# A change to a kernel

A Trainium2 kernel in raw Bass. Each change is traced through the code before it is run; then its result is given, and at the end why.

## The inputs

The reference program's inputs, by name, type and shape:

~~~text
L0_attn_x: float32 [16, 256, 128]
L0_attn_w_qkv: float32 [128, 384]
L0_attn_b_qkv: float32 [384]
L0_attn_w_fc: float32 [128, 128]
L0_attn_b_fc: float32 [128]
L0_ffn_gate_w: float32 [64, 128]
L0_ffn_gate_bias: float32 [64]
L0_ffn_Wg: float32 [64, 88, 128]
L0_ffn_Wu: float32 [64, 88, 128]
L0_ffn_Wd: float32 [64, 128, 88]
L0_ffn_Sg: float32 [176, 128]
L0_ffn_Su: float32 [176, 128]
L0_ffn_Sd: float32 [128, 176]
L0_c: float32 [16, 128]
L0_wmod: float32 [128, 768]
L1_attn_Wq: float32 [128, 128]
L1_attn_Wk: float32 [128, 128]
L1_attn_Wv: float32 [128, 128]
L1_attn_Wb: float32 [128, 16]
L1_attn_Wo: float32 [128, 128]
L1_attn_bo: float32 [128]
L1_ffn_router_w: float32 [128, 9]
L1_ffn_router_b: float32 [9]
L1_ffn_w1: float32 [8, 128, 512]
L1_ffn_w2: float32 [8, 512, 128]
L1_c: float32 [16, 128]
L1_wmod: float32 [128, 768]
~~~

## The kernel

This version passes the check below. Parts that the changes do not touch are left out, as marked.

~~~python
from contextlib import ExitStack
import numpy as np
import concourse.bass as bass
from concourse import mybir
F32 = mybir.dt.float32
BF16 = mybir.dt.bfloat16
F32R = mybir.dt.float32r
ALU = mybir.AluOpType
ACT = mybir.ActivationFunctionType
AX = mybir.AxisListType
P = 128
D = 128
BATCH, SEQ = 16, 256
TOK = BATCH * SEQ
TILES = TOK // P
HEADS, DEPTH = 16, 8
LN_EPS = 1e-5
BANK = 512
def ds(start, size):
    return bass.ds(start, size)
PARTS = 3
PAIRS = PARTS * PARTS
ROWS = PAIRS * DEPTH
ROWS_M = ROWS + PARTS
HALF = HEADS // 2
GROUP = 4
GROUPS = HEADS // GROUP
BUFS = 3
PEELED = 4
FIRST = -3
STACK_DMAS = 2
OUT_DMAS = 2 * PARTS
VW = 32
def attention(nc, T, x_fm, x_tm, mod):
# ... lines 35 to 38 left out
    with ExitStack() as ctx:
        def sb(name, shape, dt=F32):
            return ctx.enter_context(nc.sbuf_tensor(name, shape, dt))
        def sem(name):
            return ctx.enter_context(nc.semaphore(name))
# ... lines 44 to 63 left out
        bounce = nc.dram_tensor("qk_parts", [BUFS, 2, PARTS, PARTS, DEPTH, HEADS, SEQ], BF16, kind="Internal").ap()
        nbounce = nc.dram_tensor("max_parts", [BUFS, 2, PARTS, HALF, SEQ], BF16, kind="Internal").ap()
        ps = T["psum"]
# ... lines 67 to 100 left out
        def live(k):
            return {
                "xn": 0 <= k + 3 < BATCH, "proj": 0 <= k + 2 < BATCH, "load": 0 <= k + 1 < BATCH, "p1": 0 <= k < BATCH,
                "p2": 0 <= k - 1 < BATCH, "tail": 0 <= k - 2 < BATCH,
            }
        def heads(g, part=None):
            first = GROUP * g + (GROUP // 2 if part == 1 else 0)
            return range(first, first + (GROUP if part is None else GROUP // 2))
        def run(eng, iteration):
            for n in range(FIRST, PEELED):
                iteration(n, n)
            with eng.Fori(0, (BATCH - 3 - PEELED) // BUFS) as i:
                for k in range(PEELED, PEELED + BUFS):
                    iteration(BUFS * i + k, k)
            for n in range(BATCH - 3, BATCH + 2):
                iteration(n, n)
        @block.tensor
        def _(pe):
            def transpose_negm(n, k, half, bank):
                pe.wait_ge(msplit, 5 * (2 * n + half + 1))
                for tt in range(2):
                    mm = pe.matmul(ps[0:PARTS * HALF, bank, SEQ + tt * P:SEQ + (tt + 1) * P],
                                   mpart[:, half, tt, :, :].rearrange("p i h -> p (i h)"), ident_bf[:], start=True, stop=True)
                return mm
            def scores(n, k, g, part=None):
                f = live(k)
                for h in heads(g, part):
# ... lines 128 to 137 left out
                    if f["p2"]:
                        m, j = n - 1, k - 1
                        if h % HALF == 0:
                            pe.wait_ge(nrows_in[h // HALF], 16 * (m + 1))
                        if j > 0 or h >= 2:
                            pe.wait_ge(exp_done, HEADS * m + h - 1)
                        for st in range(2):
# ... lines 145 to 161 left out
            def iteration(n, k):
# ... lines 163 to 171 left out
                scores(n, k, 0, 0)
                if f["p1"] or f["p2"]:
                    if f["p1"]:
                        if k >= 3:
# ... lines 176 to 187 left out
                if f["tail"]:
# ... lines 189 to 192 left out
                    if f["proj"]:
                        pe.wait_ge(qk_ready, n + 3)
                    if f["p1"] or f["p2"]:
                        pe.wait_ge(v_ready, n + 1)
                        pe.wait_ge(nrow_ready, 2 * n)
# ... lines 198 to 204 left out
                scores(n, k, 2, 0)
                if f["p1"] or f["xn"]:
                    if f["tail"]:
                        pe.wait_ge(a_ready, n - 1)
# ... lines 209 to 234 left out
        def _(dve):
            def maxima(n, k, g):
                if not live(k)["p1"]:
                    return
                for h in range(GROUP * g, GROUP * (g + 1)):
                    dve.wait_ge(p1_done, HEADS * n + h + 1)
                    if h == 0 and k >= 2:
                        dve.wait_ge(vn_done, n)
                    nc.vector.tensor_reduce(negm[:, k % BUFS, h // HALF, h % HALF, :],
                                            ps[:, P1[h % 2], :].rearrange("p (t s) -> p t s", t=2),
                                            AX.X, ALU.max, negate=True).then_inc(max_done, 1)
            def split_maxima(n, k, half):
# ... lines 247 to 251 left out
                if k >= 1:
                    dve.wait_ge(vn_done, n + 1) if half else dve.wait_ge(xt_done, n + 3)
                dve.wait_ge(max_done, HEADS * n + HALF * (half + 1))
                nc.vector.tensor_copy(to(0), whole).then_inc(msplit, 1)
# ... lines 256 to 304 left out
        def _(act):
            def exps(n, k, g, part=None):
                for h in heads(g, part):
                    act.wait_ge(p2_done, HEADS * n + h + 1)
                    if h % GROUP == 0 and (k > 0 or g >= 2):
                        act.wait_ge(pv_done, GROUPS * n + g - 1)
                    nc.scalar.activation(pt[:, h % (2 * GROUP), :, :].rearrange("p s t -> p (s t)"), ps[:, P2[h % 2], :],
                                         ACT.Exp, scale=float(1.0 / np.sqrt(np.float32(DEPTH)))).then_inc(exp_done, 1)
            def cut(n, k, i):
                if i == 0:
                    act.wait_ge(qk_ready, n + 3)
                    if k >= -1:
                        act.wait_ge(part_out, 16 * OUT_DMAS * (n + 2))
                else:
                    act.wait_ge(rest_ready, 2 * (n + 2) + i)
                nc.scalar.activation(part[:, i, :], (qk, rest, rest2)[i][:], ACT.Copy).then_inc(part_ready, 1)
            def iteration(n, k):
# ... lines 322 to 324 left out
                if f["p2"]:
                    exps(n - 1, k - 1, 0, 0)
                if f["p1"] or f["p2"]:
                    act.wait_ge(vn_done, n + 1)
                if f["p1"]:
# ... lines 330 to 352 left out
                if f["p2"]:
                    exps(n - 1, k - 1, 2, 0)
                if f["p1"] or f["xn"]:
                    act.wait_ge(xt_done, n + 4)
                    if f["xn"]:
# ... lines 358 to 384 left out
            def move_rows(n, k, half):
                pool.wait_ge(nrow_ready, 2 * n + half + 1)
                pool.sem_inc(rows_turn, 1)
                pool.dma_start(nbounce[k % BUFS, half].rearrange("i h t -> (i h) t"), npart[:]).then_inc(nrows_out, 16)
                pool.wait_ge(nrows_out, 16 * (2 * n + half + 1))
                pool.sem_inc(rows_turn, 1)
                pool.dma_start(qs[ROWS:ROWS_M, k % BUFS, HALF * half:HALF * (half + 1), :], nbounce[k % BUFS, half])\
                    .then_inc(nrows_in[half], 16)
            def iteration(n, k):
                f = live(k)
                if f["p2"]:
                    move_rows(n - 1, k - 1, 1)
                if f["p1"]:
                    move_rows(n, k, 0)
                if f["tail"]:
                    b = n - 2
                    pool.wait_ge(upd_ready, n - 1)
                    cols = x_fm[:, ds(b * SEQ, SEQ)]
                    nc.gpsimd.tensor_tensor(cols, cols, upd[:], ALU.add).then_inc(x_added, 1)
# ... lines 404 to 413 left out
            def held(name, x):
                if isinstance(x, int):
                    return x
                r = sp.alloc_register(name)
                sp.reg_mov(r, x)
                return sp.snap(r)
            def load_stack(buf, stack, q):
                sp.dma_start(stack[0:ROWS, buf, :, :], bounce[buf, q].rearrange("b a d h t -> (b a d) h t")).then_inc(stacked, 16)
# ... lines 422 to 445 left out
MODS = 6
def setup(nc, T, A):
    with ExitStack() as ctx:
        def sb(name, shape, dt=F32):
            return ctx.enter_context(nc.sbuf_tensor(name, shape, dt))
        def sem(name):
            return ctx.enter_context(nc.semaphore(name))
# ... lines 453 to 463 left out
        one = sb("su_one", [1, 1])
# ... lines 465 to 469 left out
        ps = T["psum"]
        x_in = sem("su_x_in")
        c_in = sem("su_c_in")
        w_loaded = sem("su_w_loaded")
        silu_done = sem("su_silu_done")
        mod_done = sem("su_mod_done")
        bias_done = sem("su_bias_done")
# ... lines 477 to 484 left out
        def _(sp):
            sp.dma_start(T["x_tm"][:], A["x_tm"]).then_inc(x_in, 16)
            sp.wait_ge(w_loaded, 16 * 10)
            sp.dma_start(T["x_fm"][:], A["x_fm"]).then_inc(T["x_fm_in"], 16)
            sp.dma_start(T["w_gu"][:, WG:WU], A["wg"]).then_inc(T["ffn0_loaded"], 16)
            sp.dma_start(T["w_gu"][:, WU:WD], A["wu"]).then_inc(T["ffn0_loaded"], 16)
            for name in EARLY_LOADS:
                sp.dma_start(T[name][:], A[name]).then_inc(T["ffn0_loaded"], 16)
        @block.gpsimd
        def _(pool):
            pool.memset(one[:], 1.0).then_inc(pool_done, 1)
            pool.memset(T["eps"][:], LN_EPS).then_inc(eps_set, 1)
        @block.scalar
        def _(act):
            act.dma_start(c_fm[:], A["c_fm"]).then_inc(c_in, 16)
            act.dma_start(wmod[:], A["wmod"]).then_inc(c_in, 16)
            for dst, src in ((w_in[:], A["w_qk"]), (b_in[:], A["b_qk"]), (rot[:], A["rot"]), (T["w_v"][:], A["w_v"]),
                             (T["w_fc"][:], A["w_fc"]), (T["bv_col"][:], A["b_v"]), (T["bfc_col"][:], A["b_fc"]),
                             (T["ident"][:], A["ident"]), (T["ident_bf"][:], A["ident_bf"]), (T["bo_col"][:], A["b_o"])):
                act.dma_start(dst, src).then_inc(w_loaded, 16)
            act.wait_ge(c_in, 32)
            nc.scalar.activation(cs[:], c_fm[:], ACT.Silu).then_inc(silu_done, 1)
            act.wait_ge(var_ready, 1)
            act.wait_ge(eps_set, 1)
            nc.scalar.activation(dm[:], var[:], ACT.Sqrt).then_inc(std_ready, 1)
        @block.tensor
        def _(pe):
            pe.wait_ge(silu_done, 1)
            for l in range(2):
                for m in range(MODS):
                    at = (l * MODS + m) * BATCH
                    mm = pe.matmul(ps[:, 0, at:at + BATCH], wmod[:, l, m * D:(m + 1) * D], cs[:, l, :], start=True, stop=True)
            mm.then_inc(mod_done, 1)
            pe.wait_ge(rot_ready, 1)
            pe.wait_ge(pool_done, 1)
            for c in range(2):
                mm = pe.matmul(ps[:, 1, c:c + 1], b_rot[:, c * P:(c + 1) * P], one[:], start=True, stop=True)
            mm.then_inc(bias_done, 1)
# ... lines 523 to 573 left out
CHUNK = 512
CHUNKS = TOK // CHUNK
CT = CHUNK // P
CB = CHUNK // SEQ
class LayerNorm:
    def __init__(self, nc, ctx, name, T, xc, hc, nt, bank, part):
        self.nc, self.T, self.xc, self.hc, self.part = nc, T, xc, hc, part
        self.ps = T["psum"][:, bank, :]
        sb = lambda n, s: ctx.enter_context(nc.sbuf_tensor(f"{name}_{n}", s, F32))
        self.st, self.mv, self.sd = sb("st", [P, CT, 6]), sb("mv", [P, CT, 2]), sb("sd", [P, CT])
        self.rs = self.sd
        self.nt = nt
        sem = lambda n: ctx.enter_context(nc.semaphore(f"{name}_{n}"))
# ... lines 587 to 593 left out
    def pe_x(self, pe):
        for t in range(CT):
            mm = pe.transpose(self.ps[:, t * P:(t + 1) * P], self.xc[:, t * P:(t + 1) * P], self.T["ident"][:])
        mm.then_inc(self.x_tm, 1)
    def dve_stats(self, dve, c):
        v = self.nc.vector
        dve.wait_ge(self.x_tm, c + 1)
        for t in range(CT):
            ins = v.bn_stats(self.st[:, t, :], self.ps[:, t * P:(t + 1) * P])
        ins.then_inc(self.mean, 1)
        dve.wait_ge(self.mean, 2 * c + 1)
        v.sem_inc(self.turn, 1)
        for t in range(CT):
            ins = v.bn_aggr(self.mv[:, t, :], self.st[:, t, :])
        ins.then_inc(self.mean, 1)
    def act_std(self, act, c):
        act.wait_ge(self.mean, 2 * c + 2)
        self.nc.scalar.activation(self.sd[:], self.mv[:, :, 1], ACT.Sqrt, bias=self.T["eps"][:, 0:1]).then_inc(self.std, 1)
    def dve_norm(self, dve, c):
        v = self.nc.vector
        dve.wait_ge(self.std, c + 1)
        v.reciprocal(self.rs[:], self.sd[:]).then_inc(self.norm, 1)
        dve.wait_ge(self.norm, 2 * c + 1)
        for t in range(CT):
            ins = v.tensor_scalar(self.nt[:, t, :], self.ps[:, t * P:(t + 1) * P], self.mv[:, t, 0:1], self.rs[:, t:t + 1],
                                  ALU.subtract, ALU.mult)
        ins.then_inc(self.norm, 1)
    def pe_n(self, pe, c):
        pe.wait_ge(self.norm, 2 * c + 2)
        for t in range(CT):
            mm = pe.transpose(self.ps[:, t * P:(t + 1) * P], self.nt[:, t, :], self.T["ident"][:])
        mm.then_inc(self.n_fm, 1)
    def act_h(self, act, c, chunk=None):
        act.wait_ge(self.n_fm, c + 1)
        for i in range(CB):
            b = CB * (c if chunk is None else chunk) + i
            ins = self.nc.scalar.activation(self.hc[:, i * SEQ:(i + 1) * SEQ], self.ps[:, i * SEQ:(i + 1) * SEQ], ACT.Identity,
                                            bias=self.T["shift"][:, self.part, ds(b, 1)],
                                            scale=self.T["scale1"][:, self.part, ds(b, 1)])
        ins.then_inc(self.h, 1)
def cols(t, c, size=CHUNK):
    return t[:, ds(c * size, size)]
class Steps:
    def __init__(self, eng, sem, base=0):
        self.eng, self.sem, self.base, self.n = eng, sem, base, 0
    def done(self, ins, wait=True):
        ins.then_inc(self.sem, 1)
        self.n += 1
        if wait:
            self.eng.wait_ge(self.sem, self.base + self.n)
EXPERTS, HIDDEN = 64, 88
EGROUPS, EPG = 8, 8
TOP_GROUPS = 4
ROUTED_SCALE = 2.5
EHALF = EXPERTS // 2
TAKEN = -1.0e30
UNMATCHED = -2.0e30
def route0(nc, T, A):
    x_fm, h_fm, ps = T["x_fm"], T["h_fm"], T["psum"]
    with ExitStack() as ctx:
        def sb(name, shape, dt=F32):
            return ctx.enter_context(nc.sbuf_tensor(name, shape, dt))
        def sem(name):
            return ctx.enter_context(nc.semaphore(name))
        xc, hc = sb("r0_xc", [P, 2, CHUNK]), sb("r0_hc", [P, 2, CHUNK])
        ln = [LayerNorm(nc, ctx, f"r0_ln{i}", T, xc[:, i, :], hc[:, i, :], sb(f"r0_nt{i}", [P, CT, D]), i, 1) for i in range(2)]
        LB = 6
        N = TILES * EXPERTS
# ... lines 662 to 665 left out
        G = TILES * EGROUPS
# ... lines 667 to 684 left out
        def has(k):
            return 0 <= k < CHUNKS
        pair = {}
        def nth(c, k):
            return c // 2 if isinstance(c, int) else pair["i"] + (k - 4) // 2
        def run(eng, step_):
            for c in range(4):
                step_(c, c)
            with eng.Fori(2, CHUNKS // 2) as i:
                pair["i"] = i
                for k in (4, 5):
                    step_(2 * i + k - 4, k)
            for c in range(CHUNKS, CHUNKS + 2):
                step_(c, c)
        @block.sync
        def _(sp):
            sp.dma_start(gate_w[:], A["gate_w"]).then_inc(loaded, 16)
            sp.dma_start(gate_b[:], A["gate_b"]).then_inc(loaded, 16)
            routed = ROUTED_TILES * D
            sp.dma_start(T["w_d"][:, 0:routed], A["wd"]).then_inc(T["ffn0_loaded"], 16)
            sp.dma_start(T["w_d"][0:SHARED_ROWS, routed:HT * D], A["sd"]).then_inc(T["ffn0_loaded"], 16)
            for c in range(CHUNKS):
                sp.wait_ge(tr_kept[c % 2], c // 2 + 1)
                sp.dma_start(cols(T["rw_dram"], c), cols(rw_fm, c)[0:EXPERTS]).then_inc(rw_out, 16)
            sp.wait_ge(rw_out, 16 * CHUNKS)
# ... lines 710 to 739 left out
            def step_(c, k):
                if has(k):
                    if k >= 2:
                        act.wait_ge(ln[k % 2].x_tm, nth(c, k))
                    nc.scalar.activation(xc[:, k % 2, :], cols(x_fm, c), ACT.Copy).then_inc(xc_ready, 1)
                if has(k - 1):
                    if k - 1 >= 2:
                        act.wait_ge(lg_done, c - 2)
                        act.wait_ge(h_kept, c - 2)
                    ln[(k - 1) % 2].act_h(act, nth(c - 1, k - 1), c - 1)
                if has(k):
                    ln[k % 2].act_std(act, nth(c, k))
# ... lines 752 to 762 left out
            def step_(c, k):
                if has(k - 1):
                    ln[(k - 1) % 2].dve_norm(dve, nth(c - 1, k - 1))
                if has(k):
                    ln[k % 2].dve_stats(dve, nth(c, k))
                if has(k - 2):
                    dve.wait_ge(ln[k % 2].h, nth(c - 2, k - 2) + 1)
                    v.tensor_copy(cols(h_fm, c - 2), hc[:, k % 2, :]).then_inc(h_kept, 1)
                    dve.wait_ge(lg_done, c - 1)
                    v.tensor_copy(lg[:, ds((c - 2) * CT * EXPERTS, CT * EXPERTS)], ps[:, LB + k % 2, 0:CT * EXPERTS]).then_inc(lg_kept, 1)
# ... lines 773 to 817 left out
ROUTED_TILES = EXPERTS * HIDDEN // P
SHARED_TILES, SHARED_ROWS = 2, HIDDEN
HT = ROUTED_TILES + SHARED_TILES
HALF_TILES = ROUTED_TILES // 2
LAG = 3
AHEAD = 3
HIDDEN_ALL = EXPERTS * HIDDEN + SHARED_TILES * SHARED_ROWS
KD = 2 * DEPTH
LT = SEQ // P
QKV1 = 3 * D + HEADS
DPFP_EPS = 1e-6
# ... lines 829 to 835 left out
SEL = HALF_TILES * P // 2
TOP1 = 2
EARLY_LOADS = ("wqkv", "wo", "wr", "b_r1", "sel1")
FFN0_LOADS = len(EARLY_LOADS) + 4
ROUTER_STEPS = 20
WG, WU, WD = 0, HIDDEN_ALL, 2 * HIDDEN_ALL
WEIGHTS = 2 * HIDDEN_ALL + HT * D
FREE_G = (HIDDEN_ALL - T1 * P) // P
W_SLOTS = 5
RB_SLOTS = 4
def owners(j):
    rows = range(P * j, P * (j + 1))
    return [(max(HIDDEN * e, rows[0]) - rows[0], min(HIDDEN * (e + 1), rows[-1] + 1) - rows[0], e)
            for e in range(rows[0] // HIDDEN, rows[-1] // HIDDEN + 1)]
def rb_loads(slot, j):
    return sum(len(owners(i)) for i in range(j) if i % RB_SLOTS == slot)
def slot_of(j):
    return j % 4 if j < HT - 10 else (j - (HT - 10)) % 5
def uses(slot, j):
    return sum(slot_of(i) == slot for i in range(j))
def w1_low(j):
    return WG + P * j
def w2_low(j):
    return WU + P * j
def w1_high(j):
    if j < FREE_G:
        return WG + P * (T1 + j)
    if j < 2 * FREE_G:
        return WU + P * (T1 + j - FREE_G)
    return WD + P * (T1 + j - 2 * FREE_G)
def weights_at(T, at, width, rounded=""):
    tensor, start = (T["w_gu" + rounded], at) if at < WD else (T["w_d" + rounded], at - WD)
    return tensor[:, start:start + width]
NULL_AT = WD + P * (2 * T1 - 2 * FREE_G)
def experts(nc, T, A, out):
    x_fm, h_fm, ps, rw = T["x_fm"], T["h_fm"], T["psum"], T["rw"]
    wqkv, wo, wr = (T[k] for k in ("wqkv", "wo", "wr"))
    with ExitStack() as ctx:
        def sb(name, shape, dt=F32):
            return ctx.enter_context(nc.sbuf_tensor(name, shape, dt))
        def sem(name):
            return ctx.enter_context(nc.semaphore("e_" + name))
        act_g = gu = sb("e_gu", [P, 2, CHUNK])
        hm = sb("e_hm", [P, 4, CHUNK])
        h_hi, h_lo = sb("e_hhi", [P, CHUNK], F32R), sb("e_hlo", [P, CHUNK], F32R)
        ring = sb("e_ring", [P, 4 * CHUNK], F32R)
        w_slots = [ring[:, s * CHUNK:(s + 1) * CHUNK] for s in range(4)] + [T["sel_buf_r"][:, SEL:SEL + CHUNK]]
        null = weights_at(T, NULL_AT, CHUNK)
        split = nc.dram_tensor("w_split", [HT, P, CHUNK], F32, kind="Internal").ap()
        xc = sb("e_x", [P, CHUNK])
        hc = y_fm = sb("e_h", [P, CHUNK])
        nt = sb("e_nt", [P, CT, D])
        y_tm = sb("e_y", [P, CT, D])
        phi = sb("e_phi", [P, 2, CT, HEADS, KD])
        psum_r = prec = sb("e_prec", [P, 2 * CT * HEADS])
        vv = sb("e_v", [P, CT, D])
        beta = sb("e_beta", [P, CT, HEADS])
        state = sb("e_state", [P, LT, HEADS, DEPTH, KD])
        prod = sb("e_prod", [P, LT, HEADS, DEPTH, KD])
        vbar = sb("e_vbar", [P, LT, D])
        u = vbar
        raw = prod[:, 0].rearrange("p h v k -> p (h v k)").rearrange("p (q a k) -> p q a k", q=2, k=KD)
        mx, sm, rs = (sb(f"e_{n}", [P, CT]) for n in ("mx", "sm", "rs"))
        pr, w0, w1 = (sb(f"e_{n}", [P, CT, E1]) for n in ("pr", "w0", "w1"))
        top = sb("e_top", [P, CT, 8])
        parts = sb("e_parts", [P, CT, PARTS, E1], BF16)
        g1 = rw[:, 0, :]
        rb = rw[:, 1, :].bitcast(F32).rearrange("p (s c) -> p s c", c=CHUNK)
        GB, UB, RB, ACC, SIDE = (0, 1), (2, 3), (4, 5), 6, 7
        HB, NB = GB, 2
        side = ps[:, SIDE, :]
        ln_a = LayerNorm(nc, ctx, "e_lna", T, xc, hc, nt, SIDE, 2)
        ln_b = LayerNorm(nc, ctx, "e_lnb", T, xc, hc, nt, SIDE, 3)
        wh_done = sem("wh_done")
        wl_done = sem("wl_done")
        hh_done = sem("hh_done")
        hl_done = sem("hl_done")
        gate_done = sem("gate_done")
        ur_done = sem("ur_done")
        silu_done = sem("silu_done")
        gu_done = sem("gu_done")
        hm_done = sem("hm_done")
        acc_done = sem("acc_done")
        x_new = sem("x_new")
        x_kept = sem("x_kept")
# ... lines 921 to 959 left out
        PHI, NORM, PRODUCTS = 2, 3, 6
        KEY, OUTER, QUERY = (1, 2), (3, 4), (5, 6)
        POOL_STEPS = NORM + CB * PRODUCTS
        def pool_at(m, s, p):
            return POOL_STEPS * m + NORM + PRODUCTS * s + p
        V_SLOT = {24: (0, 0, 0), 25: (0, 0, 1), 26: (0, 1, 0), 27: (0, 1, 1),
                  38: (1, 0, 0), 39: (1, 0, 1), 40: (1, 1, 0), 41: (1, 1, 1)}
        ADD_SLOT = {29: (0, 0), 31: (0, 1), 43: (1, 0), 45: (1, 1)}
        Y_SLOT = {33: (0, 0, 0), 34: (0, 0, 1), 35: (0, 1, 0), 36: (0, 1, 1)}
        Y_LAST = {2: (1, 0, 0), 3: (1, 0, 1), 5: (1, 1, 0), 6: (1, 1, 1)}
        X_SLOT = 1
        def live(k):
            return {"a": 0 <= k - 1 < CHUNKS, "b": 0 <= k - 2 < CHUNKS}
        SPREAD = HT + 10
        def tile_of(p):
            return int(1.65 * p) if p <= SPREAD else int(1.65 * SPREAD) + p - SPREAD
        PEELED1 = 4
        assert tile_of(HT + 45) < T1 * PEELED1
        def beside(q, j, jobs):
            for p in range(2 * HT):
                if tile_of(p) == T1 * q + j:
                    jobs(CHUNKS + p // HT, CHUNKS + p // HT, p % HT)
        def run(eng, block0, block1):
            for c in range(3):
                block0(c, c)
            with eng.Fori(3, CHUNKS - 1) as c:
                block0(c, 3)
            block0(CHUNKS - 1, CHUNKS - 1)
            for q in range(PEELED1):
                block1(q, q)
            with eng.Fori(PEELED1, CHUNKS) as q:
                block1(q, PEELED1)
        def rows(j):
            return P if j < ROUTED_TILES else SHARED_ROWS
        def slot(j):
            return 3 if j == HT - 1 else j % 3
        def w_slot(j, i, w=slice(0, 2)):
            return w_slots[slot_of(j)].rearrange("p (i w c) -> p i w c", i=2, w=2)[:, i, w, 0:rows(j)]
        def gate_up(j):
            at = P * j if j < ROUTED_TILES else P * ROUTED_TILES + SHARED_ROWS * (j - ROUTED_TILES)
            return T["w_gu"][:].rearrange("p (w c) -> p w c", w=2)[:, :, at:at + rows(j)]
        def part(at):
            return weights_at(T, at, P, "_r")
        @block.sync
        def _(sp):
            def load_rb(c, j):
                if j >= ROUTED_TILES:
                    return
                if c > 0 or j >= RB_SLOTS:
                    sp.wait_ge(gu_done, ROUTED_TILES * c + j - RB_SLOTS + 1)
                s = j % RB_SLOTS
                for first, last, e in owners(j):
                    sp.dma_start(rb[first:last, s, :], T["rw_dram"][e:e + 1, c * CHUNK:(c + 1) * CHUNK].broadcast_to([last - first, CHUNK]))\
                        .then_inc(rb_in[s], 16)
            for j in range(HT):
# ... lines 1015 to 1032 left out
        def _(pe):
            pe.wait_ge(T["ffn0_loaded"], 16 * FFN0_LOADS)
            def three(out, w_hi, w_lo, x_hi, x_lo, first=True, last=True):
                pe.matmul(out, w_hi, x_hi, start=first, stop=False)
                pe.matmul(out, w_lo, x_hi, start=False, stop=False)
                return pe.matmul(out, w_hi, x_lo, start=False, stop=last)
            def down(c, j, k):
                if j == 0 and k > 0:
                    pe.wait_ge(x_new, c)
                pe.wait_ge(hm_done, HT * c + j + 1)
                mm = pe.matmul(ps[:, ACC, :], weights_at(T, WD + P * j, P)[0:rows(j), :], hm[0:rows(j), slot(j), :],
                               start=(j == 0), stop=(j == HT - 1))
                if j == HT - 1:
                    mm.then_inc(acc_done, 1)
            def tile(c, j, k):
                r, g = rows(j), HT * c + j
                if j == 0 and k > 0:
                    down(c - 1, HT - 3, k)
                    down(c - 1, HT - 2, k)
                if j == 0:
                    pe.wait_ge(hl_done, c + 1)
                if k == 0:
                    pe.wait_ge(wl_done, j + 1)
                else:
                    s = slot_of(j)
                    pe.wait_ge(split_in[s], 16 * uses(s, HT) * (c - 1) + 16 * (uses(s, j) + 1))
                if k > 0 or j >= 2:
                    pe.wait_ge(silu_done, g - 1)
                three(ps[0:r, GB[j % 2], :], w_slot(j, 0, 0), w_slot(j, 1, 0), h_hi[:], h_lo[:]).then_inc(gate_done, 1)
                if j >= LAG:
                    down(c, j - LAG, k)
                elif k > 0 and j == 1:
                    down(c - 1, HT - 1, k)
                if k > 0 or j >= 2:
                    pe.wait_ge(hm_done, g - 1)
                mm = three(ps[0:r, UB[j % 2], :], w_slot(j, 0, 1), w_slot(j, 1, 1), h_hi[:], h_lo[:])
                mm.then_inc(ur_done, 1)
            def project(m, t):
                if t == 0:
                    pe.wait_ge(ln_a.h, m + 1)
                else:
                    pe.wait_ge(pr_kept, CT * m + t)
                pe.matmul(side[:, 0:QKV1], hc[:, t * P:(t + 1) * P], wqkv[:], start=True, stop=True).then_inc(pr_done, 1)
            def jobs(c, k, j):
                f = live(k)
                if f["a"]:
                    m = c - 1
                    if j == 4:
                        pe.wait_ge(x_new, m + 1)
                        if k > 1:
                            pe.wait_ge(beta_done, m)
# ... lines 1084 to 1090 left out
                if f["b"]:
                    m = c - 2
                    if j == 17:
                        if f["a"]:
                            pe.wait_ge(beta_done, c)
                        else:
                            pe.wait_ge(g1_kept, m)
                        pe.wait_ge(y_done, 2 * (CT * m + CT))
# ... lines 1099 to 1121 left out
            def block0(c, k):
                for j in range(HT):
                    jobs(c, k, j)
                    tile(c, j, k)
            def spread(c, e):
                return pe.matmul(ps[:, NB if e == NE1 else RB[e % 2], :], T["sel1"][0:PARTS * E1, e, :],
                                 g1[0:PARTS * E1, ds(c * CHUNK, CHUNK)], start=True, stop=True)
            def down1(c, j, k):
                if j == 0:
                    if k > 0:
                        pe.wait_ge(acc1_read, c)
                    else:
                        pe.wait_ge(x_new, CHUNKS)
                if k == 0 and j == 0:
                    pe.wait_ge(T["ffn1_loaded"], 32)
                pe.wait_ge(m_done, T1 * c + j + 1)
                pe.matmul(ps[:, ACC, :], weights_at(T, w2_low(j), P), hm[:, j % RING1, :], start=(j == 0), stop=(j == T1 - 1))\
                    .then_inc(down1_done, 1)
            def up1(c, j, k):
                e, g = j // F1T, T1 * c + j
                if j == 0:
                    pe.wait_ge(hl_done, CHUNKS + c + 1)
                if k == 0:
                    pe.wait_ge(w1l_done, j + 1)
                    if j < 2:
                        pe.wait_ge(silu_done, HT * CHUNKS - 1 + j)
                if j % F1T == 0 and (k > 0 or e >= 2):
                    pe.wait_ge(m_done, g - F1T)
                if j == 0 and k > 0:
                    pe.wait_ge(nh_done, c)
                if k > 0 or j >= 2:
                    pe.wait_ge(gelu_done, g - 1)
                three(ps[:, HB[j % 2], :], part(w1_high(j)), part(w1_low(j)), h_hi[:], h_lo[:]).then_inc(up1_done, 1)
            def block1(c, k):
                for j in range(T1):
                    beside(c, j, jobs) if k < PEELED1 else None
                    if k == 0 and j == 0:
                        down(CHUNKS - 1, HT - 3, CHUNKS)
                        down(CHUNKS - 1, HT - 2, CHUNKS)
                    if k == 0 and j == 1:
                        down(CHUNKS - 1, HT - 1, CHUNKS)
# ... lines 1163 to 1170 left out
                    if j == 0:
                        up1(c, j, k)
                    if j == (1 if k == 0 else 0):
                        if k == 0:
                            pe.wait_ge(hm_done, HT * CHUNKS)
                        spread(c, NE1).then_inc(rn_done, 1)
                        spread(c, 0).then_inc(r1_done, 1)
# ... lines 1178 to 1183 left out
        def _(act):
            a = nc.scalar.activation
            def h_high(n, c):
                a(h_hi[:], cols(h_fm, c), ACT.Copy).then_inc(hh_done, 1)
            def weights_high(j):
                if uses(slot_of(j), j) > 0:
                    act.wait_ge(split_out[slot_of(j)], 16 * uses(slot_of(j), j))
                a(w_slot(j, 0), gate_up(j), ACT.Copy).then_inc(wh_done, 1)
            def w1_highs(j):
                if j == 0:
                    act.wait_ge(T["ffn1_loaded"], 32)
                if j in (0, 2 * FREE_G):
                    act.wait_ge(wl_done, HT) if j == 0 else act.wait_ge(acc_done, CHUNKS)
                a(part(w1_high(j)), weights_at(T, w1_low(j), P), ACT.Copy).then_inc(w1h_done, 1)
            def jobs(c, k, j):
# ... lines 1199 to 1227 left out
                if f["b"]:
# ... lines 1229 to 1239 left out
                        for i in range(CB):
                            b = CB * m + i
                            ins = a(cols(h_fm, b, SEQ), side[:, i * SEQ:(i + 1) * SEQ], ACT.Identity,
                                    bias=T["shift"][:, 3, ds(b, 1)], scale=T["scale1"][:, 3, ds(b, 1)])
                        ins.then_inc(h1_kept, 1)
                    if j == 35:
                        act.wait_ge(shifted, m + 1)
                        a(pr[:], w0[:], ACT.Exp).then_inc(exp_done, 1)
                    if j == 45:
                        act.wait_ge(g1t_done, m + 1)
                        a(g1[0:PARTS * E1, ds(m * CHUNK, CHUNK)], side[0:PARTS * E1, :], ACT.Copy).then_inc(g1_kept, 1)
            def block0(c, k):
                for j in range(HT):
                    r, g = rows(j), HT * c + j
                    act.wait_ge(gate_done, g + 1)
                    if k > 0 or j >= 2:
                        act.wait_ge(hm_done, g - 1)
                    a(act_g[0:r, j % 2, :], ps[0:r, GB[j % 2], :], ACT.Silu).then_inc(silu_done, 1)
                    if j == HT - 1:
                        act.wait_ge(ur_done, HT * (c + 1))
                        if k == CHUNKS - 1:
                            act.wait_ge(h1_kept, 1)
                        h_high(c + 1, c + 1 if k < CHUNKS - 1 else 0)
                    if k == 0 and j < HT - AHEAD:
                        weights_high(j + AHEAD)
                    if k == CHUNKS - 1 and j >= HT - AHEAD:
                        w1_highs(j + AHEAD - HT)
                    jobs(c, k, j)
            def block1(c, k):
                for j in range(T1):
                    g = T1 * c + j
                    if j == 0 and k > 0:
                        act.wait_ge(up1_done, g)
                        act.wait_ge(h1_kept, c + 1)
                        h_high(0, c)
                    act.wait_ge(up1_done, g + 1)
                    if k > 0 or j >= 2:
                        act.wait_ge(m_done, g - 1)
                    else:
                        act.wait_ge(hm_done, HT * CHUNKS)
                    a(gu[:, j % 2, :], ps[:, HB[j % 2], :], ACT.Gelu).then_inc(gelu_done, 1)
                    if k == 0:
                        if j + AHEAD < T1:
                            w1_highs(j + AHEAD)
                    beside(c, j, jobs) if k < PEELED1 else None
            act.wait_ge(T["ffn0_loaded"], 16 * FFN0_LOADS)
            for j in range(AHEAD):
# ... lines 1287 to 1290 left out
        def _(dve):
            v = nc.vector
            def h_low(n, c):
                dve.wait_ge(hh_done, n + 1)
                v.tensor_tensor(h_lo[:], cols(h_fm, c), h_hi[:].bitcast(F32), ALU.subtract).then_inc(hl_done, 1)
            def weights_low(n, j):
                dve.wait_ge(wh_done, n)
                v.tensor_tensor(w_slot(j, 1), gate_up(j), w_slot(j, 0).bitcast(F32), ALU.subtract).then_inc(wl_done, 1)
            def low_of(low, high, high_done, low_done, j):
                dve.wait_ge(high_done, j + 1)
                v.tensor_tensor(part(low(j)), weights_at(T, low(j), P), part(high(j)).bitcast(F32), ALU.subtract).then_inc(low_done, 1)
            def product_sum(out, z, half):
                at = slice(half * D // 2, (half + 1) * D // 2)
                return v.tensor_reduce(out[:, at], prod[:, z].rearrange("p h v k -> p (h v) k")[:, at], AX.X, ALU.add)
            def y_sum(m, s, z, half):
                dve.wait_ge(pool_step, pool_at(m, s, QUERY[z]))
                product_sum(y_tm[:, LT * s + z, :], z, half).then_inc(y_done, 1)
            def router(m):
                s = Steps(dve, r_step, ROUTER_STEPS * m)
                over = lambda ap: ap.unsqueeze(2).broadcast_to([P, CT, E1])
                lg = side[:, 0:CT * E1].rearrange("p (t e) -> p t e", e=E1)
                s.done(v.tensor_tensor(w1[:], lg, T["b_r1"][:].unsqueeze(1).broadcast_to([P, CT, E1]), ALU.add))
                s.done(v.tensor_reduce(mx[:], w1[:], AX.X, ALU.max))
                v.tensor_tensor(w0[:], w1[:], over(mx[:]), ALU.subtract).then_inc(shifted, 1)
                return s
            def router_gates(m, s):
                over = lambda ap: ap.unsqueeze(2).broadcast_to([P, CT, E1])
                dve.wait_ge(exp_done, m + 1)
                s.done(v.tensor_reduce(sm[:], pr[:], AX.X, ALU.add))
                s.done(v.reciprocal(rs[:], sm[:]))
                s.done(v.tensor_tensor(pr[:], pr[:], over(rs[:]), ALU.mult))
                v.sem_inc(router_turn, 1)
                for t in range(CT):
                    s.done(v.max(top[:, t, :], pr[:, t, :]), t == CT - 1)
            def router_rank(s):
                s.done(v.memset(top[:, :, TOP1:8], UNMATCHED))
                v.sem_inc(router_turn, 1)
                for t in range(CT):
                    s.done(v.match_replace(out=w1[:, t, :], in_to_replace=top[:, t, :], in_values=pr[:, t, :],
                                           imm_value=TAKEN), t == CT - 1)
            def router_cut(s):
                s.done(v.scalar_tensor_tensor(w0[:], w1[:], TAKEN / 2, pr[:], ALU.is_lt, ALU.mult))
                s.done(v.tensor_copy(parts[:, :, 0, :], w0[:]))
                s.done(v.tensor_tensor(w1[:], w0[:], parts[:, :, 0, :], ALU.subtract))
                s.done(v.tensor_copy(parts[:, :, 1, :], w1[:]))
                s.done(v.tensor_tensor(w0[:], w1[:], parts[:, :, 1, :], ALU.subtract))
                s.done(v.tensor_copy(parts[:, :, 2, :], w0[:]))
                v.sem_inc(cut, 1)
                assert s.n == ROUTER_STEPS
            held = {}
            def jobs(c, k, j):
                f = live(k)
                if f["a"]:
                    m = c - 1
                    if j == X_SLOT:
# ... lines 1346 to 1350 left out
                        for i in range(CB):
                            b = CB * m + i
                            ins = v.scalar_tensor_tensor(xc[:, i * SEQ:(i + 1) * SEQ], ps[:, ACC, i * SEQ:(i + 1) * SEQ],
                                                         T["gate"][:, 1, ds(b, 1)], cols(x_fm, b, SEQ), ALU.mult, ALU.add)
                        ins.then_inc(x_new, 1)
# ... lines 1356 to 1380 left out
                if f["b"]:
# ... lines 1382 to 1384 left out
                    if j == 21:
                        dve.wait_ge(wo_done, m + 1)
                        if k > 2:
                            dve.wait_ge(ln_b.x_tm, m)
                        dve.wait_ge(x_kept, m + 2 if f["a"] else CHUNKS)
                        for i in range(CB):
                            b = CB * m + i
# ... lines 1392 to 1401 left out
                    if j == 36:
                        router_gates(m, held["router"])
                    if j == 37:
                        router_rank(held["router"])
                    if j == 40:
                        router_cut(held["router"])
            def block0(c, k):
                for j in range(HT):
                    r, g = rows(j), HT * c + j
                    if j == X_SLOT:
                        jobs(c, k, j)
                    dve.wait_ge(ur_done, g + 1)
                    if j < ROUTED_TILES:
                        s = j % RB_SLOTS
                        dve.wait_ge(rb_in[s], 16 * rb_loads(s, ROUTED_TILES) * c + 16 * rb_loads(s, j + 1))
                        v.tensor_tensor(ps[:, RB[j % 2], :], ps[0:r, UB[j % 2], :], rb[:, s, :], ALU.mult).then_inc(gu_done, 1)
                        dve.wait_ge(silu_done, g + 1)
                        dve.wait_ge(gu_done, ROUTED_TILES * c + j + 1)
                        v.tensor_tensor(hm[:, slot(j), :], ps[:, RB[j % 2], :], act_g[:, j % 2, :], ALU.mult).then_inc(hm_done, 1)
                    else:
                        dve.wait_ge(silu_done, g + 1)
                        v.tensor_tensor(hm[0:r, slot(j), :], ps[0:r, UB[j % 2], :], act_g[0:r, j % 2, :], ALU.mult).then_inc(hm_done, 1)
                    if j == HT - 1:
                        h_low(c + 1, c + 1 if k < CHUNKS - 1 else 0)
                    if k == 0 and j < HT - AHEAD:
                        weights_low(g + AHEAD + 1, j + AHEAD)
                    if k == CHUNKS - 1 and j >= HT - AHEAD:
                        low_of(w1_low, w1_high, w1h_done, w1l_done, j + AHEAD - HT)
                    if j != X_SLOT:
                        jobs(c, k, j)
            def result(m):
                dve.wait_ge(down1_done, T1 * (m + 1))
                v.tensor_tensor(null, ps[:, ACC, :], null, ALU.add).then_inc(acc1_read, 1)
                dve.wait_ge(acc1_read, m + 1)
                for i in range(CB):
                    b = CB * m + i
                    x = cols(x_fm, b, SEQ)
                    ins = v.scalar_tensor_tensor(x, null[:, i * SEQ:(i + 1) * SEQ], T["gate"][:, 3, ds(b, 1)], x, ALU.mult, ALU.add)
                ins.then_inc(x_done, 1)
            def block1(c, k):
                for j in range(T1):
# ... lines 1443 to 1446 left out
                    dve.wait_ge(r1_done, NE1 * c + e + 1)
                    if k > 0 or j >= RING1:
                        dve.wait_ge(down1_done, g - RING1 + 1)
                    v.tensor_tensor(hm[:, j % RING1, :], ps[:, RB[e % 2], :], gu[:, j % 2, :], ALU.mult).then_inc(m_done, 1)
                    if k == 0:
                        if j + AHEAD < T1:
# ... lines 1453 to 1455 left out
                    if j == 2 * LAG1:
                        dve.wait_ge(rn_done, c + 1)
                        v.tensor_tensor(null, ps[:, NB, :], cols(h_fm, c), ALU.mult).then_inc(nh_done, 1)
                    beside(c, j, jobs) if k < PEELED1 else None
            for j in range(AHEAD):
                weights_low(j + 1, j)
# ... lines 1462 to 1465 left out
        def _(pool):
# ... lines 1467 to 1472 left out
            PIECES = 4
            def pieces(out, x, y, op):
                n = out.shape[1] // PIECES
                for i in range(PIECES):
                    at = slice(n * i, n * (i + 1))
                    ins = tt(out[:, at], x[:, at], y[:, at], op)
                return ins
# ... lines 1480 to 1512 left out
PI_ALL = 2 * DEPTH // 2
NAMES = ("x_fm", "x_tm", "c_fm", "wmod", "w_qk", "b_qk", "w_v", "b_v", "w_fc", "b_fc", "b_o", "ident", "rot", "ident_bf",
         "gate_w", "gate_b", "wg", "wu", "wd", "sd", "wqkv", "wo", "wr", "b_r1", "sel1", "w1", "w2")
def adaln_two_blocks(nc, *args):
    A, out = dict(zip(NAMES, args[:-1])), args[-1]
    with ExitStack() as ctx:
        T = {}
        def sb(name, shape, dt=F32, scope=ctx):
            T[name] = scope.enter_context(nc.sbuf_tensor(name, shape, dt))
        def second_name(name, shape):
            T[name + "_r"] = nc.alloc_sbuf_tensor_at(name + "_r", shape, F32R, offset=nc.sbuf_base - 4 * shape[1])
# ... lines 1524 to 1530 left out
        T["psum"] = ctx.enter_context(nc.psum_tensor("psum", [P, 8, BANK], F32))
        for name in ("x_fm_in", "ffn0_loaded", "ffn1_loaded"):
            T[name] = ctx.enter_context(nc.semaphore(name))
# ... lines 1534 to 1542 left out
        second_name("w_d", [P, WEIGHTS - WD])
        sb("sel_buf", [P, RING1 * CHUNK])
        second_name("sel_buf", [P, RING1 * CHUNK])
        sb("rw", [P, 2, TOK], BF16)
        T["rw_dram"] = nc.dram_tensor("rw_fm", [EXPERTS, TOK], F32, kind="Internal").ap()
        route0(nc, T, A)
        experts(nc, T, A, out)
def layout(i):
# ... lines 1551 to 1569 left out
    a["rot"] = f(np.broadcast_to(np.stack([np.tile(np.cos(ang), (2, 1)), np.tile(np.sin(ang), (2, 1))]), (P, 2, PI_ALL, HEADS)))
# ... lines 1571 to 1582 left out
    a["sel1"] = f(np.tile(np.broadcast_to(np.eye(E1)[:, :, None], (E1, E1, P)), (PARTS, 1, 1)).astype(bf16))
# ... lines 1584 to 1586 left out
def kernel(**inputs):
    import concourse.bacc as bacc
    from concourse.bass_utils import run_bass_kernel_spmd
    nc = bacc.Bacc("TRN2", target_bir_lowering=False, num_devices=1)
    placed = layout({name: np.asarray(a) for name, a in inputs.items()})
    arrays = {f"in_{name}": np.ascontiguousarray(placed[name]) for name in NAMES}
    args = [nc.dram_tensor(f"in_{name}", arrays[f"in_{name}"].shape, mybir.dt.from_np(arrays[f"in_{name}"].dtype),
                           kind="ExternalInput").ap() for name in NAMES]
    args.append(nc.dram_tensor("out", (D, TOK), F32, kind="ExternalOutput").ap())
    adaln_two_blocks(nc, *args)
    r = run_bass_kernel_spmd(nc, [arrays], core_ids=[0])
    return np.ascontiguousarray(np.asarray(r.results[0]["out"]).T).reshape(BATCH, SEQ, D)
~~~

## The check

Each version is built for the chip and then run in the instruction-level simulator with its race detector on. The run must end, and the outputs must be finite and agree with the reference within bounds. A version can fail by a data race, a semaphore race, a deadlock, NaN or inf, wrong values, a read of memory that it has not written, or a refusal by the build. The simulator fills memory that was never written with NaN and refuses most reads of bytes that still belong to an earlier tile.

## Change 1, to the kernel above

~~~diff
--- before.py
+++ after.py
@@ -901,8 +901,8 @@
         parts = sb("e_parts", [P, CT, PARTS, E1], BF16)
         g1 = rw[:, 0, :]
         rb = rw[:, 1, :].bitcast(F32).rearrange("p (s c) -> p s c", c=CHUNK)
-        GB, UB, RB, ACC, SIDE = (0, 1), (2, 3), (4, 5), 6, 7
-        HB, NB = GB, 2
+        GB, UB, ACC, SIDE = (0, 1), (2, 3, 4), 6, 7
+        HB, RB, NB = GB, (4, 5), 2
         side = ps[:, SIDE, :]
         ln_a = LayerNorm(nc, ctx, "e_lna", T, xc, hc, nt, SIDE, 2)
         ln_b = LayerNorm(nc, ctx, "e_lnb", T, xc, hc, nt, SIDE, 3)
@@ -993,6 +993,10 @@
             return P if j < ROUTED_TILES else SHARED_ROWS
         def slot(j):
             return 3 if j == HT - 1 else j % 3
+        def bank(j):
+            return UB[1 if j == HT - 1 else j % 3]
+        def freed(g, j):
+            return g + 1 - (2 if j in (1, HT - 1) else 4 if j in (0, 2) else 3)
         def w_slot(j, i, w=slice(0, 2)):
             return w_slots[slot_of(j)].rearrange("p (i w c) -> p i w c", i=2, w=2)[:, i, w, 0:rows(j)]
         def gate_up(j):
@@ -1063,9 +1067,9 @@
                     down(c, j - LAG, k)
                 elif k > 0 and j == 1:
                     down(c - 1, HT - 1, k)
-                if k > 0 or j >= 2:
-                    pe.wait_ge(hm_done, g - 1)
-                mm = three(ps[0:r, UB[j % 2], :], w_slot(j, 0, 1), w_slot(j, 1, 1), h_hi[:], h_lo[:])
+                if k > 0 or j >= 3:
+                    pe.wait_ge(hm_done, freed(g, j))
+                mm = three(ps[0:r, bank(j), :], w_slot(j, 0, 1), w_slot(j, 1, 1), h_hi[:], h_lo[:])
                 mm.then_inc(ur_done, 1)
             def project(m, t):
                 if t == 0:
@@ -1414,13 +1418,13 @@
                     if j < ROUTED_TILES:
                         s = j % RB_SLOTS
                         dve.wait_ge(rb_in[s], 16 * rb_loads(s, ROUTED_TILES) * c + 16 * rb_loads(s, j + 1))
-                        v.tensor_tensor(ps[:, RB[j % 2], :], ps[0:r, UB[j % 2], :], rb[:, s, :], ALU.mult).then_inc(gu_done, 1)
+                        v.tensor_tensor(ps[:, bank(j), :], ps[:, bank(j), :], rb[:, s, :], ALU.mult).then_inc(gu_done, 1)
                         dve.wait_ge(silu_done, g + 1)
                         dve.wait_ge(gu_done, ROUTED_TILES * c + j + 1)
-                        v.tensor_tensor(hm[:, slot(j), :], ps[:, RB[j % 2], :], act_g[:, j % 2, :], ALU.mult).then_inc(hm_done, 1)
+                        v.tensor_tensor(hm[:, slot(j), :], ps[:, bank(j), :], act_g[:, j % 2, :], ALU.mult).then_inc(hm_done, 1)
                     else:
                         dve.wait_ge(silu_done, g + 1)
-                        v.tensor_tensor(hm[0:r, slot(j), :], ps[0:r, UB[j % 2], :], act_g[0:r, j % 2, :], ALU.mult).then_inc(hm_done, 1)
+                        v.tensor_tensor(hm[0:r, slot(j), :], ps[0:r, bank(j), :], act_g[0:r, j % 2, :], ALU.mult).then_inc(hm_done, 1)
                     if j == HT - 1:
                         h_low(c + 1, c + 1 if k < CHUNKS - 1 else 0)
                     if k == 0 and j < HT - AHEAD:
~~~

### Trace

1. Hunks in order.
 - Bank names: `UB` becomes (2, 3, 4); `RB` stays (4, 5) under a new line; `HB` and `NB` keep their values.
 - Helpers: new `bank(j)` and `freed(g, j)`.
 - PE `tile`: the wait on `hm_done` before the up matmuls now starts at j >= 3 for k == 0 and uses `freed(g, j)`; the output moves to `bank(j)`.
 - DVE `block0`: the gate-weight multiply becomes in place in `bank(j)`; the second multiply and the shared-tile multiply read `bank(j)`.

2. Bank map by hand. `ROUTED_TILES` = 64*88/128 = 44 and `HT` = 46. Tiles 0, 1, 2, 3 use banks 2, 3, 4, 2. Tiles 42, 43, 44 have j % 3 = 0, 1, 2, giving banks 2, 3, 4. Tile 45 is the exception and gets `UB[1]`, bank 3. The next chunk begins again with 2, 3, 4. Adjacent tiles never share a bank: 44 to 45 is 4 to 3, and 45 to 0 is 3 to 2.

3. Does `freed` match the distance to the bank's previous user? The last reader of global tile g-d raises `hm_done` to g-d+1, so the needed value is g+1-d.
 - j = 3, c = 0: previous user tile 0, d = 3, value 1. Correct.
 - j = 20: previous user 17, d = 3. Correct.
 - j = 44: previous user 41, d = 3. Correct.
 - j = 45: previous user 43, d = 2, value g-1. Correct.
 - c = 1, j = 0, g = 46: previous user 42, d = 4, value 43. Correct.
 - c = 1, j = 1, g = 47: previous user 45, d = 2, value 46. Correct.
 - c = 1, j = 2, g = 48: previous user 44, d = 4, value 45. Correct.
 In the `Fori` body g is `HT * c + j`, and the formula only adds integer constants, just as the old `g - 1` did. All seams agree.

4. First use of banks 2, 3, 4 at c = 0 goes without an `hm_done` wait. Can an earlier phase still be reading bank 4? Before any matmul of tile 0, PE runs `pe.wait_ge(hl_done, c + 1)`. That increment comes from `h_low` on DVE, which first waits on `hh_done` from ACT. Both queues are strict FIFO for these engines in the Trainium skill's VectorE/ScalarE account, so their earlier PSUM work in `route0` precedes. Within experts, bank 4's first toucher is now PE at tile 2, and DVE reaches it only after `ur_done`. Nothing earlier in the printed experts code touches bank 4.

5. In-place multiply: `v.tensor_tensor(ps[:, bank(j), :], ps[:, bank(j), :], rb[:, s, :], ALU.mult)`. One input lies in PSUM, one in SBUF, and the output is fp32 in PSUM. The PSUM page allows one PSUM tensor input and 4-byte writes. Input and output patterns coincide exactly, so no element is read after a different element overwrote it, and a PSUM operand excludes the two-port mode. For routed tiles r is 128, so replacing `0:r` by `:` changes nothing; PE has written all 128 partitions and 512 columns.

6. Does the second multiply read the finished product? It stands after `dve.wait_ge(gu_done, ROUTED_TILES * c + j + 1)`, and the producer carries that increment. At c = 1, j = 43 this is 88, the 88th increment. The same-engine read after write is therefore covered by a semaphore. `ps` is read once and `act_g` lies in SBUF, so operands are legal.

7. Can PE write the bank between the two multiplies? PE's next user waits for the `hm_done` of this tile (step 3), not for `gu_done`. The second multiply carries `hm_done`, so both accesses are complete. While DVE works on tile g, PE may run as far as the up matmuls of g+1 or g+2, which lie in other banks: with tile 43 in bank 3, tile 44 is in 4, and tile 45 needs 43 finished; with tile 44 in bank 4, 45 is in 3, next 0 in 2, next 1 in 3. No collision arises.

8. Shared tiles: r = 88, and 44 and 45 write partitions 0:88 of banks 4 and 3. DVE reads only `0:r`. The accumulation group starts with `start=first`, which clears `has_written` in the bank's quadrants, and DVE's in-place write leaves the bits alone, so the next group's first matmul overwrites. Values cannot pick up stale sums.

9. What did the old `hm_done >= g - 1` protect besides the UB bank?
 - The `hm` ring: DVE writes `slot(j)` after `ur_done` g+1, which PE raises after `down(c, j - LAG)`; slot j % 3 was last read by exactly that down. At the seam, down 42 runs at j = 45, 43 and 44 at j = 0, 45 at j = 1. MATMULs complete in program order, so this holds without the old wait.
 - `act_g`: ACT itself waits `hm_done, g - 1`.
 - Gate banks: PE waits `silu_done, g - 1`.
 - Weight slots: ACT waits `gate_done, g + 1` before `weights_high(j + 3)`, whose slot was last used by tile j-1 or earlier; PE had also waited `wl_done` for that tile.
 - `rb` slots: SP waits on `gu_done`, raised by the only reader.
 - `h_hi`: ACT waits `ur_done, HT * (c + 1)`.

10. Could the weaker wait break PE's jobs on bank 7? The printed ones wait by themselves: `beta_done`, `pr_kept`, `y_done`, `ln_a.h`. Moreover `down(c, j - LAG)` already waits `hm_done` g-2, which is the new value in the common case, so only one tile of slack is added. The remaining lines of `jobs` are left out and are not guessed at.

11. Handover to block1. `spread(c, NE1)` writes bank 2 and `spread(c, 0)` writes `RB[0]` = 4, which now has tile 44's DVE read as its last user. At k == 0 the line `pe.wait_ge(hm_done, HT * CHUNKS)` stands before both. `up1` writes banks 0 and 1, guarded by `silu_done`. Bank 5 is now idle until block1. Lines 1163 to 1170 and 1178 to 1183 are left out; the printed order puts the first spreads after the wait.

12. Deadlock? Every changed wait is equal (j = 1, 45) or lower than before, and DVE's and ACT's waits keep their values. The chain gate, silu, up, multiply has no new edge, so no cycle appears. `hm_done` is raised only by DVE in order, so no wait can be met by a wrong increment.

13. Weighing: bank rotation, wait distances at both chunk seams, in-place legality and the block1 handover all close. The riskiest new access is PE's write into bank 4 and, around it, tile 45's use of bank 3 two tiles after 43; `pe.wait_ge(hm_done, freed(g, j))` with its special cases closes that, and `hm_done, HT * CHUNKS` closes the spread into bank 4. The remaining risk lies in left-out job lines. The forecast is a pass.

Verdict before the run: it passes the check (chance of passing: 91 in 100).

### Result

The version passed the check.

## Why change 1 passed

A near version was refused by the build:

~~~text
AssertionError: tensor_tensor: in0 and in1 cannot both be in PSUM; an instruction reads at most one non-scalar input from PSUM (copy one to SBUF first)
  line 1290, in experts: @block.vector
  line 1463, in _: run(dve, block0, block1)
  line 984, in run: block0(c, c)
  line 1420, in block0: v.tensor_tensor(hm[:, slot(j), :], ps[:, UB[bank(j)], :], ps[:, GB[bank(j)], :], ALU.mult).then_inc(hm_done, 1)
~~~

From that version to this one (the hunks that bear on the fault; 4 others are left out):

~~~diff
--- before.py
+++ after.py
@@ -876,5 +876,5 @@
         def sem(name):
             return ctx.enter_context(nc.semaphore("e_" + name))
-        gu = sb("e_gu", [P, 2, CHUNK])
+        act_g = gu = sb("e_gu", [P, 2, CHUNK])
         hm = sb("e_hm", [P, 4, CHUNK])
         h_hi, h_lo = sb("e_hhi", [P, CHUNK], F32R), sb("e_hlo", [P, CHUNK], F32R)
@@ -1255,5 +1257,7 @@
                     r, g = rows(j), HT * c + j
                     act.wait_ge(gate_done, g + 1)
-                    a(ps[0:r, GB[bank(j)], :], ps[0:r, GB[bank(j)], :], ACT.Silu).then_inc(silu_done, 1)
+                    if k > 0 or j >= 2:
+                        act.wait_ge(hm_done, g - 1)
+                    a(act_g[0:r, j % 2, :], ps[0:r, GB[j % 2], :], ACT.Silu).then_inc(silu_done, 1)
                     if j == HT - 1:
                         act.wait_ge(ur_done, HT * (c + 1))
@@ -1415,11 +1419,11 @@
                         s = j % RB_SLOTS
                         dve.wait_ge(rb_in[s], 16 * rb_loads(s, ROUTED_TILES) * c + 16 * rb_loads(s, j + 1))
-                        v.tensor_tensor(ps[:, UB[bank(j)], :], ps[:, UB[bank(j)], :], rb[:, s, :], ALU.mult).then_inc(gu_done, 1)
+                        v.tensor_tensor(ps[:, bank(j), :], ps[:, bank(j), :], rb[:, s, :], ALU.mult).then_inc(gu_done, 1)
                         dve.wait_ge(silu_done, g + 1)
                         dve.wait_ge(gu_done, ROUTED_TILES * c + j + 1)
-                        v.tensor_tensor(hm[:, slot(j), :], ps[:, UB[bank(j)], :], ps[:, GB[bank(j)], :], ALU.mult).then_inc(hm_done, 1)
+                        v.tensor_tensor(hm[:, slot(j), :], ps[:, bank(j), :], act_g[:, j % 2, :], ALU.mult).then_inc(hm_done, 1)
                     else:
                         dve.wait_ge(silu_done, g + 1)
-                        v.tensor_tensor(hm[0:r, slot(j), :], ps[0:r, UB[bank(j)], :], ps[0:r, GB[bank(j)], :], ALU.mult).then_inc(hm_done, 1)
+                        v.tensor_tensor(hm[0:r, slot(j), :], ps[0:r, bank(j), :], act_g[0:r, j % 2, :], ALU.mult).then_inc(hm_done, 1)
                     if j == HT - 1:
                         h_low(c + 1, c + 1 if k < CHUNKS - 1 else 0)
~~~

The change puts the gate-weight product back into its PSUM bank, so the second multiply could most easily break by reading two PSUM tensors. It stays legal in `v.tensor_tensor(hm[:, slot(j), :], ps[:, bank(j), :], act_g[:, j % 2, :], ALU.mult)`: `act_g` is the SBUF tensor `e_gu`, filled by `a(act_g[0:r, j % 2, :], ps[0:r, GB[j % 2], :], ACT.Silu)`.

The near version ran Silu in place in `GB[bank(j)]` and multiplied `ps[:, UB[bank(j)], :]` by `ps[:, GB[bank(j)], :]`. The build refused exactly that line: "in0 and in1 cannot both be in PSUM". The rule comes from the message. The Trainium skill's PSUM page gives the chip's side: the second PSUM tensor is read as zeros, with no error.

The in-place product itself has one PSUM input and one SBUF input, `rb`. Reuse of the bank is held by `pe.wait_ge(hm_done, freed(g, j))`. The distance is 3 in the common case, 4 at tiles 0 and 2, and 2 at tiles 1 and 45; each equals the gap to the bank's previous user. What a wrong distance would do is not run.

The trace in hindsight. The forecast was right. Steps 3, 5 and 6 decided it: wait distances, one PSUM input per multiply, and the `gu_done` wait between the two. Recounted: tile 45 shares bank 3 with 43 and waits for g-1; at c = 1, tiles 0, 1 and 2 wait for 43, 46 and 45; the `gu_done` wait at c = 1, j = 43 is 88. Step 4 rests on left-out lines: the first `h_high` and `h_low` calls, and the end of `route0`. Steps 10 and 11 leave `jobs` and parts of `block1` unseen. For the simulator and its race detector, the pass settles these doubts; for the chip it settles nothing.

To carry over. When a product moves in place into a rotating PSUM bank, check that each multiply still takes its other tensor from SBUF, and recount the wait distance to the bank's previous user at both ends of the loop, where the rotation is irregular.
